# A change to a kernel

A Trainium2 kernel in raw Bass. Each change is traced through the code before it is run; then its result is given, and at the end why.

## The inputs

The reference program's inputs, by name, type and shape:

~~~text
x: float32 [4, 1024, 512]
cond_2048: float32 [4, 1024]
cond_1024: float32 [4, 512]
L0_cond_norm1_g: float32 [512]
L0_cond_norm1_b: float32 [512]
L0_cond_norm2_g: float32 [512]
L0_cond_norm2_b: float32 [512]
L0_cond_Wx: float32 [1024, 512]
L0_cond_bx: float32 [1024]
L0_cond_Wz: float32 [1024, 512]
L0_cond_bz: float32 [1024]
L0_cond_Wf: float32 [512, 1024]
L0_cond_bf: float32 [512]
L0_cond_Wada: float32 [1536, 1024]
L0_cond_bada: float32 [1536]
L0_cond_Wc1: float32 [1024, 1024]
L0_cond_bc1: float32 [1024]
L0_cond_Wc2: float32 [1024, 1024]
L0_cond_bc2: float32 [1024]
L0_cond_Wdbc1: float32 [96, 1024]
L0_cond_Wdt1: float32 [1024, 64]
L0_cond_bdt1: float32 [1024]
L0_cond_Alog1: float32 [1024, 16]
L0_cond_Dp1: float32 [1024]
L0_cond_Wdbc2: float32 [96, 1024]
L0_cond_Wdt2: float32 [1024, 64]
L0_cond_bdt2: float32 [1024]
L0_cond_Alog2: float32 [1024, 16]
L0_cond_Dp2: float32 [1024]
~~~

## The kernel

This version passes the check below. Parts that the changes do not touch are left out, as marked.

~~~python
import concourse.bass as bass
from concourse import mybir
from contextlib import ExitStack
fp32 = mybir.dt.float32
ALU = mybir.AluOpType
ACT = mybir.ActivationFunctionType
B, S, D, E, N, R = 4, 1024, 512, 1024, 16, 64
P = 128
TC = 512
NC = B * S // TC
DT = D // P
ET = E // P
KE = E // P
TB = TC // P
NG = 4
GR = N // NG
RD = R + 2 * N
# ... lines 18 to 24 stand in the diff
class Count:
    def __init__(self, b, i, per_b, per_i, c):
        self.b, self.i, self.per_b, self.per_i, self.c = b, i, per_b, per_i, c
    def __add__(self, o):
        if isinstance(o, int):
            return Count(self.b, self.i, self.per_b, self.per_i, self.c + o)
        return Count(self.b, self.i, self.per_b + o.per_b, self.per_i + o.per_i, self.c + o.c)
    def __sub__(self, o):
        return self + o * -1
    def __mul__(self, k):
        return Count(self.b, self.i, self.per_b * k, self.per_i * k, self.c * k)
    __rmul__ = __mul__
    def value(self):
        assert self.c >= 0 and self.per_b >= 0 and self.per_i >= 0
        v = self.c
        if self.per_i:
            v = self.i * self.per_i + v
        if self.per_b:
            v = self.b * self.per_b + v
        return v
def value(x):
    return x if isinstance(x, int) else x.value()
def setup_kernel(nc, t, scratch):
    with ExitStack() as ctx:
        def sb(name, shape):
            return ctx.enter_context(nc.sbuf_tensor(name, shape, fp32))
        def sem(name):
            return ctx.enter_context(nc.semaphore(name))
        gate = t["gate"]
        ident = t["ident"]
        xn2 = sb("xn2", [P, NC * TB, D])
        wada = xn2[:, 0:24, :].rearrange("p a d -> p (a d)").rearrange("p (k m) -> p k m", k=KE)
        wz = sb("wz", [P, KE, D])
        gs = sb("gs", [P, B, 2, D])
        wct = sb("wct", [P, 2, KE, P])
        wcz = sb("wcz", [P, 2, D])
        wczt = sb("wczt", [P, 2, D])
        xin = sb("xin", [P, 2, TB, D])
# ... lines 63 to 68 left out
        par = sb("par", [P, 2, ET, NP_])
# ... lines 70 to 83 left out
        c_in, wada_in, rows_in, fold_in, cols_in = (sem(n) for n in
                                                    ("c_in", "wada_in", "rows_in", "fold_in", "cols_in"))
        wct_in = [sem(f"wct_in{j}") for j in range(2)]
        id_ready, gs_out, gs_in, par_out = (sem(n) for n in ("id_ready", "gs_out", "gs_in", "par_out"))
        cc_step, silu_ready, ada_mm, row_step, par_ready = (sem(n) for n in (
            "cc_step", "silu_ready", "ada_mm", "row_step", "par_ready"))
        gate_ready, fold_mm, wcz_ready, bcz_ready, wczt_mm, wczt_ready = (sem(n) for n in (
            "gate_ready", "fold_mm", "wcz_ready", "bcz_ready", "wczt_mm", "wczt_ready"))
        proj_ready, bias_ready, bias_mm = (sem(n) for n in ("proj_ready", "bias_ready", "bias_mm"))
        wcz_out = [sem(f"wcz_out{j}") for j in range(2)]
        x_in = [sem(f"x_in{j}") for j in range(2)]
        stats_step, ve_ready, rs_ready, n0_ready, n1_ready, x1_ready, xsk_ready, n2_ready, xsk_out = (
            sem(n) for n in ("stats_step", "ve_ready", "rs_ready", "n0_ready", "n1_ready", "x1_ready",
                             "xsk_ready", "n2_ready", "xsk_out"))
        xnt_mm, xnt_ready, dbc_mm, dbo_ready = (sem(n) for n in (
            "xnt_mm", "xnt_ready", "dbc_mm", "dbo_ready"))
        xnt_out = [sem(f"xnt_out{j}") for j in range(2)]
        dbo_out = [sem(f"dbo_out{j}") for j in range(2)]
# ... lines 102 to 104 left out
        def _(sp):
            sp.dma_start(ct[:], t["cT"]).then_inc(c_in, 16)
            for n, (src, m) in enumerate((("g1", 0), ("b1", 0), ("bada", 0), ("bada", 1))):
                sp.dma_start(rows[:, n, :], t[src][m * D:(m + 1) * D].partition_broadcast(B)).then_inc(rows_in, 16)
# ... lines 109 to 111 left out
            sp.dma_start(par[:], t["par"]).then_inc(fold_in, 16)
# ... lines 113 to 115 left out
            def gain_round_trip():
                sp.wait_ge(row_step, 4)
                sp.dma_start(scratch["gs"], rows[:, 4:6, :]).then_inc(gs_out, 16)
                sp.wait_ge(gs_out, 16)
                sp.dma_start(gs[:].rearrange("p b m d -> p (b m d)"),
                             scratch["gs"].rearrange("b m d -> (b m d)").partition_broadcast(P)).then_inc(gs_in, 16)
            for f in range(NF):
# ... lines 123 to 127 left out
                if f >= 3:
                    g = f - 3
                    sp.wait_ge(wczt_ready, g + 1)
                    sp.dma_start(scratch["wz"][g], wczt[:, g % 2, :]).then_inc(wcz_out[g % 2], 16)
            for g in range(NF - 3, NF):
                sp.wait_ge(wczt_ready, g + 1)
                sp.dma_start(scratch["wz"][g], wczt[:, g % 2, :]).then_inc(wcz_out[g % 2], 16)
            sp.wait_ge(par_ready, 2)
            sp.wait_ge(bcz_ready, NF)
            sp.dma_start(scratch["par"].rearrange("f p n -> p f n"),
                         par[:].rearrange("p a e n -> p (a e) n")).then_inc(par_out, 16)
            for c in range(NC):
                for r in ([c, NC] if c == NC - 2 else [c]):
                    if r == c:
                        sp.wait_ge(xnt_ready, DT * (c + 1))
                    sp.dma_start(scratch["xn"][r], xnt[:, c % 2]).then_inc(xnt_out[c % 2], 16)
                for d in range(2):
                    sp.wait_ge(dbo_ready, 2 * c + d + 1)
                    for r in ([c, NC] if c == NC - 2 else [c]):
                        sp.dma_start(scratch["dl"][d, r], dbo[0:R, d, :]).then_inc(dbo_out[d], 16)
                        sp.dma_start(scratch["bc"][d, r], dbo[R:RD, d, :]).then_inc(dbo_out[d], 16)
# ... lines 149 to 154 left out
        def _(pool):
            nc.gpsimd.memset(mhalf[:], -0.5)
            nc.gpsimd.memset(ident[:], 0.0).then_inc(id_ready, 1)
# ... lines 158 to 164 left out
            with pool.Fori(0, NC // 2) as b:
                for k in range(2):
                    c = 2 * b + k
                    for half in range(2):
                        pool.wait_ge(ve_ready, 2 * c + half + 1)
                        nc.gpsimd.tensor_tensor(rs[:], ve[:], mhalf[:], ALU.pow).then_inc(rs_ready, 1)
                        if half == 0:
                            for j in range(TB):
                                pool.wait_ge(n1_ready, TB * c + j + 1)
                                nc.gpsimd.tensor_tensor(xin[:, k, j, :], xin[:, k, j, :], shift[:],
                                                        ALU.add).then_inc(x1_ready, 1)
# ... lines 176 to 181 left out
                    pool.dma_start(scratch["xs"][c], xsk[:]).then_inc(xsk_out, 16)
# ... lines 183 to 188 left out
        def _(act):
# ... lines 190 to 192 left out
            nc.scalar.activation(cc[:], cc[:], ACT.Exp, scale=-1.0).then_inc(cc_step, 1)
            act.wait_ge(cc_step, 2)
            nc.scalar.activation(cc[:], cc[:], ACT.Ln, bias=1.0).then_inc(cc_step, 1)
            act.wait_ge(cc_step, 3)
            nc.scalar.activation(cc[:], cc[:], ACT.Exp, scale=-1.0).then_inc(cc_step, 1)
            act.wait_ge(fold_in, 64)
            nc.scalar.activation(par[:, :, :, PA:PA + N].rearrange("p a e n -> p (a e) n"),
                                 par[:, :, :, PA:PA + N].rearrange("p a e n -> p (a e) n"),
                                 ACT.Exp).then_inc(par_ready, 1)
            for f in range(NF + 1):
                if f < NF:
# ... lines 204 to 206 left out
                    nc.scalar.activation(wcz[:, f % 2, :], ps[f % 2][:], ACT.Copy).then_inc(wcz_ready, 1)
                    act.wait_ge(bias_mm, f + 1)
                    bcz = par[:, f // ET, f % ET, PBZ:PBZ + 1]
                    nc.scalar.activation(bcz, ps[4][:, f:f + 1], ACT.Identity, bias=bcz).then_inc(bcz_ready, 1)
                if f >= 1:
# ... lines 212 to 214 left out
                    nc.scalar.activation(wczt[:, (f - 1) % 2, :], ps[2 + (f - 1) % 2][:], ACT.Copy).then_inc(wczt_ready, 1)
            act.wait_ge(cols_in, 64)
            for c in range(NC):
# ... lines 218 to 220 left out
                for d in range(DT):
                    act.wait_ge(xnt_mm, DT * c + d + 1)
                    nc.scalar.activation(xnt[:, c % 2, d, :], ps[d][:], ACT.Identity, scale=cols[:, 0, d:d + 1],
                                         bias=cols[:, 1, d:d + 1]).then_inc(xnt_ready, 1)
        @block.vector
        def _(dve):
            dve.wait_ge(c_in, 16)
            nc.vector.tensor_scalar(cc[:], ct[:], LOW, None, ALU.max).then_inc(cc_step, 1)
            dve.wait_ge(cc_step, 4)
            nc.vector.tensor_tensor(ct[:], ct[:], cc[:], ALU.mult).then_inc(silu_ready, 1)
            dve.wait_ge(par_ready, 1)
            nc.vector.tensor_scalar(par[:, :, :, PA:PA + N].rearrange("p a e n -> p (a e) n"),
                                    par[:, :, :, PA:PA + N].rearrange("p a e n -> p (a e) n"),
                                    -1.0, None, ALU.mult).then_inc(par_ready, 1)
            dve.wait_ge(ada_mm, 3)
            dve.wait_ge(rows_in, 64)
            nc.vector.scalar_tensor_tensor(out=rows[:, 3, :], in0=ps[1][0:B, :], scalar=1.0, in1=rows[:, 3, :],
                                           op0=ALU.add, op1=ALU.add).then_inc(row_step, 1)
            nc.vector.tensor_tensor(rows[:, 2, :], ps[0][0:B, :], rows[:, 2, :], ALU.add).then_inc(row_step, 1)
            dve.wait_ge(row_step, 2)
            nc.vector.tensor_tensor(rows[:, 4, :], rows[:, 0, :], rows[:, 3, :], ALU.mult)
            nc.vector.tensor_tensor(rows[:, 1, :], rows[:, 1, :], rows[:, 3, :], ALU.mult).then_inc(row_step, 1)
            dve.wait_ge(row_step, 3)
            nc.vector.tensor_tensor(rows[:, 5, :], rows[:, 1, :], rows[:, 2, :], ALU.add).then_inc(row_step, 1)
            dve.wait_ge(cols_in, 64)
            for d in range(DT):
                nc.vector.tensor_scalar(gate[:, :, d], ps[7][:, d * B:(d + 1) * B], cols[:, 2, d:d + 1], None,
                                        ALU.add).then_inc(gate_ready, 1)
            dve.wait_ge(gs_in, 16)
            def normalise(c, b, k):
                for half in range(2):
# ... lines 252 to 262 left out
                    nc.vector.tensor_scalar(ve[:], mv[:, :, 1], EPS, None, ALU.add).then_inc(ve_ready, 1)
                    dve.wait_ge(rs_ready, 2 * c + half + 1)
                    for j in range(TB):
                        if half == 0:
                            nc.vector.tensor_scalar(xin[:, k, j, :], xin[:, k, j, :], mv[:, j, 0:1], rs[:, j:j + 1],
                                                    ALU.subtract, ALU.mult).then_inc(n0_ready, 1)
                        else:
                            nc.vector.tensor_scalar(xn2[:, bass.ds(TB * c + j, 1), :], xin[:, k, j, :], mv[:, j, 0:1],
                                                    rs[:, j:j + 1], ALU.subtract, ALU.mult).then_inc(n2_ready, 1)
                    if half == 0:
                        for j in range(TB):
                            dve.wait_ge(n0_ready, TB * c + j + 1)
                            nc.vector.tensor_tensor(xin[:, k, j, :], xin[:, k, j, :], gs[:, bass.ds(b, 1), 0, :],
                                                    ALU.mult).then_inc(n1_ready, 1)
# ... lines 277 to 280 left out
            for d in range(2):
                dve.wait_ge(wczt_mm, ET * (d + 1))
                nc.vector.tensor_copy(wproj[:, d].rearrange("p a r -> p (a r)"), ps[5 + d][:, 0:DT * RD]).then_inc(proj_ready, 1)
            nc.vector.tensor_copy(dbias[:], ps[7][0:RD, 32:34]).then_inc(bias_ready, 1)
            dve.wait_ge(bias_ready, 1)
            for c in range(NC):
                for d in range(2):
# ... lines 288 to 290 left out
                    nc.vector.tensor_scalar(dbo[:, d, :], ps[4 + d][0:RD, :], dbias[:, d:d + 1], None,
                                            ALU.add).then_inc(dbo_ready, 1)
        @block.tensor
        def _(pe):
# ... lines 295 to 325 left out
            pe.wait_ge(gate_ready, DT)
# ... lines 327 to 343 left out
            for c in range(NC):
                pe.wait_ge(n2_ready, TB * (c + 1))
                for d in range(DT):
                    if c >= 1:
                        pe.wait_ge(xnt_ready, DT * (c - 1) + d + 1)
                    for j in range(TB):
                        last = nc.tensor.matmul(ps[d][:, j * P:(j + 1) * P], xn2[:, TB * c + j, d * P:(d + 1) * P],
                                                ident[:], start=True, stop=True, is_transpose=True)
                    last.then_inc(xnt_mm, 1)
                pe.wait_ge(xnt_ready, DT * (c + 1))
                pe.wait_ge(proj_ready, 2)
                for d in range(2):
                    if c >= 1:
                        pe.wait_ge(dbo_ready, 2 * (c - 1) + d + 1)
                    for k in range(DT):
                        last = nc.tensor.matmul(ps[4 + d][0:RD, :], wproj[:, d, k, :], xnt[:, c % 2, k, :],
                                                start=(k == 0), stop=(k == DT - 1))
                    last.then_inc(dbc_mm, 1)
def ssm_kernel(nc, t, scratch):
    with ExitStack() as ctx:
        def sb(name, shape):
            return ctx.enter_context(nc.sbuf_tensor(name, shape, fp32))
        def sem(name):
            return ctx.enter_context(nc.semaphore(name))
        gate, ident = t["gate"], t["ident"]
        bcb = sb("bcb", [P, 2, GR, NG, TC])
        decay = sb("decay", [P, 2, NG, TC])
        state = sb("state", [P, GR, NG, TC])
        xn = sb("xn", [P, 2, DT, TC])
# ... lines 373 to 408 stand in the diff
                    return Count(b, i, per_b, per_i if n in (1, 2) else 0, c)
                self.b, self.s = count(1, 0, 0), s
                self.first, self.last = n == 0, n == ET - 1
                self.j = n % 2
                self.backward = s >= 2
                tile = count(0, 2, n)
                pair = count(0, 1, n // 2)
# ... lines 416 to 431 stand in the diff
            with eng.Fori(0, B) as b:
                for s in range(SEGS):
                    unit(Unit(b, s, None, 0))
                    with eng.Fori(0, (ET - 2) // 2) as i:
                        unit(Unit(b, s, i, 1))
                        unit(Unit(b, s, i, 2))
# ... lines 438 to 449 stand in the diff
                sp.dma_start(dl[:, s % 2, :], scratch["dl"][s // 2, chunk]).then_inc(xn_in[s % 2], 16)
            def load_row_group(which, chunk, s, g):
                rows = scratch["bc"][s // 2, chunk, N * which + NG * g:N * which + NG * (g + 1), :]
# ... lines 453 to 481 stand in the diff
                if x.last:
                    for g in range(GR):
                        for which, used in ((0, dbu_ready), (1, prod_ready)):
                            sp.wait_ge(used, value(GR * x.q + g + 1))
# ... lines 486 to 499 stand in the diff
                sp.wait_ge(c_in[g], 16 * (SEGS * B + 1))
# ... lines 501 to 536 stand in the diff
                        pe.wait_ge(y_read, value(x.q + 1))
                        for k in range(TB):
                            nc.tensor.matmul(yps[x.j][:, k * P:(k + 1) * P], ud[:, x.j, k * P:(k + 1) * P], ident[:],
                                             start=(k == 0), stop=False, is_transpose=True, skip_group_check=True)
                    pe.wait_ge(prod_ready, value(GR * x.q + g + 1))
                    for n in range(NG):
                        for k in range(TB):
                            last = nc.tensor.matmul(yps[x.j][:, k * P:(k + 1) * P], state[:, g, n, k * P:(k + 1) * P],
# ... lines 545 to 564 stand in the diff
                            last = nc.tensor.matmul(ops[d][:, k * P:(k + 1) * P], xskip[:, k, d * P:(d + 1) * P],
                                                    ident[:], start=(k == 0), stop=False, is_transpose=True,
# ... lines 567 to 589 stand in the diff
                    if g == 0:
                        act.wait_ge(delta_ready, value(x.q + 1))
                    act.wait_ge(scanned, value(GR * x.q + g + 1))
                    for n in range(NG):
                        m = NG * g + n
# ... lines 595 to 633 stand in the diff
                                            du[:, x.j:x.j + 1, :].broadcast_to([P, NG, TC]),
                                            ALU.mult).then_inc(dbu_ready, 1)
            units(pool, unit)
        @block.vector
# ... lines 638 to 672 stand in the diff
                                                   in1=res[:, d, :], op0=ALU.mult, op1=ALU.add).then_inc(res_ready, 1)
# ... lines 674 to 721 stand in the diff
def build(nc, t):
    with ExitStack() as ctx:
        scratch = {
            "gs": nc.dram_tensor("gs_s", (B, 2, D), fp32).ap(),
            "wz": nc.dram_tensor("wz_s", (2 * ET, P, D), fp32).ap(),
            "par": nc.dram_tensor("par_s", (2 * ET, P, NP_), fp32).ap(),
            "xn": nc.dram_tensor("xn_s", (NC + 1, P, DT, TC), fp32).ap(),
# ... lines 729 to 735 stand in the diff
        setup_kernel(nc, t, scratch)
        ssm_kernel(nc, t, scratch)
def kernel(**inputs):
    import numpy as np
    import concourse.bacc as bacc
    from concourse.bass_utils import run_bass_kernel_spmd
    a = {k.replace("L0_cond_", ""): np.asarray(v) for k, v in inputs.items()}
    def tiles(m):
        return m.reshape(m.shape[0] // P, P, *m.shape[1:]).swapaxes(0, 1)
    x = a["x"]
    xc = x.reshape(NC, TB, P, D).transpose(0, 2, 1, 3)
    par = np.concatenate([np.concatenate([
        tiles(a[f"Alog{d}"]),
        *(tiles(a[n].reshape(E, 1)) for n in (f"bc{d}", f"bdt{d}", f"Dp{d}", "bx"))], axis=2)[:, None]
        for d in (1, 2)], axis=1)
    arrays = {
        "x": np.concatenate([xc, xc[:2]]),
        "xT": x.reshape(B, 2, TC, DT, P).transpose(0, 1, 4, 3, 2).reshape(NC, P, DT, TC),
        "cT": tiles(a["cond_2048"].T).reshape(P, KE * B),
        "wadaT": tiles(a["Wada"].T),
        "g1": a["norm1_g"], "b1": a["norm1_b"], "bada": a["bada"], "bf": a["bf"],
        "g2": a["norm2_g"].reshape(DT, P).T, "b2": a["norm2_b"].reshape(DT, P).T,
        "bgate": a["bada"][2 * D:].reshape(DT, P).T,
        "Wz": tiles(a["Wz"]), "bz": a["bz"].reshape(KE, P).T,
        "wcT": np.concatenate([a[f"Wc{d}"].reshape(ET, P, KE, P).transpose(0, 3, 2, 1) for d in (1, 2)]),
        "wdbcT": np.stack([tiles(a[f"Wdbc{d}"].T) for d in (1, 2)], axis=1),
        "wdtT": np.concatenate([a[f"Wdt{d}"].reshape(ET, P, R).transpose(0, 2, 1) for d in (1, 2)]),
        "wxT": a["Wx"].reshape(ET, P, DT, P).transpose(0, 3, 2, 1).reshape(ET, P, D),
        "wfT": a["Wf"].T.reshape(ET, P, D),
        "par": par,
# ... lines 766 to 768 left out
    for name, v in arrays.items():
        v = np.ascontiguousarray(v)
        feed[f"in_{name}"] = v
        t[name] = nc.dram_tensor(f"in_{name}", v.shape, mybir.dt.from_np(v.dtype), kind="ExternalInput").ap()
    t["out"] = nc.dram_tensor("out_t", (NC, P, DT, TC), fp32, kind="ExternalOutput").ap()
# ... lines 774 to 776 left out
~~~

## The check

Each version is built for the chip and then run in the instruction-level simulator with its race detector on. The run must end, and the outputs must be finite and agree with the reference within bounds. A version can fail by a data race, a semaphore race, a deadlock, NaN or inf, wrong values, a read of memory that it has not written, or a refusal by the build. The simulator fills memory that was never written with NaN and refuses most reads of bytes that still belong to an earlier tile.

## Change 1, to the kernel above

~~~diff
--- before.py
+++ after.py
@@ -18,7 +18,6 @@
 SEGS = 4
 HALF = [0, 1, 1, 0]
 UPB = SEGS * ET
-BIG = 30.0
 LOW = -40.0
 EPS = 1e-5
 PA, PBZ, PBD, PDP, PBX, NP_ = 0, N, N + 1, N + 2, N + 3, N + 4
@@ -373,36 +372,38 @@
         dl = sb("dl", [R, 2, TC])
         wzs = sb("wzs", [P, 2, D])
         wdt = sb("wdt", [R, 2, P])
-        wx = sb("wx", [P, 2, D])
-        wf = sb("wf", [P, 2, D])
+        wtail = sb("wtail", [P, 2, D])
         par = sb("upar", [P, 2, NP_])
         u, delta, du, ud = (sb(n, [P, 2, TC]) for n in ("u", "delta", "du", "ud"))
         soft = sb("soft", [P, TC])
-        mx, sig, act_mx = (sb(n, [P, TC]) for n in ("mx", "sig", "act_mx"))
-        ysum = sb("ysum", [P, TC])
-        yout, yfwd, ygate = (sb(n, [P, 2, TC]) for n in ("yout", "yfwd", "ygate"))
+        mx, sig = (sb(n, [P, TC]) for n in ("mx", "sig"))
+        ym = sb("ym", [P, 2, 2, TC])
+        ygate = sb("ygate", [P, 2, TC])
         xskip = sb("xskip", [P, TB, D])
         res = sb("res", [P, DT, TC])
         carry = sb("carry", [P, ET * N])
-        first_state = sb("first_state", [P, N])
+        first_state = sb("first_state", [P, 2, N])
         yps = [ctx.enter_context(nc.psum_tensor(f"yps{j}", [P, TC], fp32)) for j in range(2)]
         zps = ctx.enter_context(nc.psum_tensor("zps", [P, TC], fp32))
         dps = ctx.enter_context(nc.psum_tensor("dps", [P, TC], fp32))
         ops = [ctx.enter_context(nc.psum_tensor(f"ops{d}", [P, TC], fp32)) for d in range(DT)]
-        unit_in, tail_in, xn_in, yfwd_in, yout_out = ([sem(f"{n}{j}") for j in range(2)] for n in (
-            "unit_in", "tail_in", "xn_in", "yfwd_in", "yout_out"))
+        unit_in, tail_in, xn_in, ym_in, ym_out = ([sem(f"{n}{j}") for j in range(2)] for n in (
+            "unit_in", "tail_in", "xn_in", "ym_in", "ym_out"))
         b_in = [sem(f"b_in{g}") for g in range(GR)]
         c_in = [sem(f"c_in{g}") for g in range(GR)]
         xskip_in, res_in, res_out = sem("xskip_in"), sem("res_in"), sem("res_out")
-        z_mm, d_mm, mx_mm, group_done, tr_mm, wf_mm, init_mm = (sem(n) for n in (
-            "z_mm", "d_mm", "mx_mm", "group_done", "tr_mm", "wf_mm", "init_mm"))
-        u_ready, exp_step, soft_ready, ud_ready, decay_ready, mx_ready, sig_step, sig_ready = (sem(n) for n in (
-            "u_ready", "exp_step", "soft_ready", "ud_ready", "decay_ready", "mx_ready", "sig_step", "sig_ready"))
-        xc_ready, delta_ready, du_ready, scanned, prod_ready, y_read, clamp_ready, act_ready, y_ready, res_ready = (
-            sem(n) for n in ("xc_ready", "delta_ready", "du_ready", "scanned", "prod_ready", "y_read",
+        z_mm, d_mm, group_done, tr_mm, tail_mm, init_mm = (sem(n) for n in (
+            "z_mm", "d_mm", "group_done", "tr_mm", "tail_mm", "init_mm"))
+        u_ready, d_read, soft_step, soft_ready, ud_ready, decay_ready, mx_ready, sig_step, sig_ready = (
+            sem(n) for n in ("u_ready", "d_read", "soft_step", "soft_ready", "ud_ready", "decay_ready",
+                             "mx_ready", "sig_step", "sig_ready"))
+        delta_ready, du_ready, scanned, prod_ready, y_read, clamp_ready, act_ready, y_ready, res_ready = (
+            sem(n) for n in ("delta_ready", "du_ready", "scanned", "prod_ready", "y_read",
                              "clamp_ready", "act_ready", "y_ready", "res_ready"))
         carried, saved, dbu_ready = sem("carried"), sem("saved"), sem("dbu_ready")
         block = ctx.enter_context(nc.Block())
+        def done(count):
+            return value(count + 1)
         class Unit:
             def __init__(self, b, s, i, n):
                 def count(per_b, per_i, c):
@@ -416,16 +417,17 @@
                 self.tile = tile
                 self.q = tile + count(UPB, 0, s * ET)
                 self.qs = pair + count(UPB // 2, 0, s * (ET // 2))
+                self.f = tile + count(2 * ET, 0, s * ET)
                 self.v = tile + count(2 * ET, 0, (s - 2) * ET)
-                self.vs = pair + count(ET, 0, (s - 2) * (ET // 2))
                 self.w = count(2, 0, s - 2)
-                self.seg = count(SEGS, 0, s)
-                self.stored = pair + count(ET, 0, 0)
+                self.direction = count(2, 0, s // 2)
                 self.next_tile = count(0, 0, 0) if self.last else tile + 1
                 self.next_s = (s + 1) % SEGS if self.last else s
                 self.next_qs = self.qs + self.j
                 self.prev_s = s - 1 if self.first else s
                 self.has_prev = not (self.first and s == 0)
+                self.prev_forward = self.has_prev and self.prev_s < 2
+                self.prev_backward = self.has_prev and self.prev_s >= 2
                 self.prev_tile = count(0, 0, ET - 1) if self.first else tile - 1
                 self.prev_qs = self.qs - (1 - self.j)
         def units(eng, unit):
@@ -438,12 +440,14 @@
                     unit(Unit(b, s, None, ET - 1))
         @block.sync
         def _(sp):
+            sp.sem_inc(res_out, 16)
             def row(count):
                 v = value(count)
                 return v if isinstance(v, int) else sp.snap(v)
-            def load_unit(j, tile):
+            def load_unit_weights(j, tile):
                 sp.dma_start(wzs[:, j, :], scratch["wz"][tile]).then_inc(unit_in[j], 16)
                 sp.dma_start(wdt[:, j, :], t["wdtT"][tile]).then_inc(unit_in[j], 16)
+            def load_unit_parameters(j, tile):
                 sp.dma_start(par[:, j, :], scratch["par"][tile]).then_inc(unit_in[j], 16)
             def load_tokens(chunk, s):
                 sp.dma_start(xn[:, s % 2], scratch["xn"][chunk]).then_inc(xn_in[s % 2], 16)
@@ -453,29 +457,30 @@
                 sp.dma_start(bcb[:, which, g].rearrange("p n t -> p (n t)"),
                              rows.rearrange("n t -> (n t)").partition_broadcast(P)
                              ).then_inc((b_in, c_in)[which][g], 16)
-            load_unit(0, 0)
+            load_unit_weights(0, 0)
+            load_unit_parameters(0, 0)
             load_tokens(0, 0)
             for g in range(GR):
                 for which in range(2):
                     load_row_group(which, 0, 0, g)
             def unit(x):
                 next_row = row(x.next_tile + (x.next_s // 2) * ET)
-                if x.backward:
-                    tile = row(x.tile)
+                tile = row(x.tile)
                 if x.first or x.last:
                     chunk, before = row(x.b * 2 + HALF[x.s]), row(x.b * 2 + HALF[x.s - 1])
                     nxt = row(x.b * 2 + (HALF[x.s + 1] if x.s < SEGS - 1 else 2))
-                sp.wait_ge(decay_ready, value(GR * x.q))
-                load_unit(1 - x.j, next_row)
-                if x.backward:
-                    if not (x.first and x.s == 2):
-                        sp.wait_ge(wf_mm, value(x.v - 1))
-                    load_tail(x.j, tile)
+                sp.wait_ge(decay_ready, done(GR * x.q))
+                load_unit_weights(1 - x.j, next_row)
+                if x.prev_forward:
+                    sp.wait_ge(mx_ready, done(x.f))
+                load_unit_parameters(1 - x.j, next_row)
+                sp.wait_ge(tail_mm, done(x.q if x.first and x.s == 0 else x.q - 1))
+                sp.dma_start(wtail[:, x.j, :], t["wfT" if x.backward else "wxT"][tile]).then_inc(tail_in[x.j], 16)
                 if x.first:
                     sp.wait_ge(z_mm, value(x.q + 2))
                     load_tokens(nxt, (x.s + 1) % SEGS)
                     if x.backward:
-                        sp.wait_ge(init_mm, value(x.w))
+                        sp.wait_ge(init_mm, done(x.w))
                         sp.dma_start(xskip[:], scratch["xs"][chunk]).then_inc(xskip_in, 16)
                     if x.s == 3:
                         store_result(before, x.w)
@@ -486,14 +491,11 @@
                             load_row_group(which, nxt, (x.s + 1) % SEGS, g)
                     if x.s == 3:
                         store_result(chunk, x.w + 1)
-            def load_tail(j, tile):
-                sp.dma_start(wx[:, j, :], t["wxT"][tile]).then_inc(tail_in[j], 16)
-                sp.dma_start(wf[:, j, :], t["wfT"][tile]).then_inc(tail_in[j], 16)
             def store_result(chunk, segments):
-                sp.wait_ge(res_ready, value(DT * segments))
+                sp.wait_ge(res_ready, done(DT * segments))
                 sp.dma_start(t["out"][chunk], res[:]).then_inc(res_out, 16)
             units(sp, unit)
-            sp.wait_ge(res_out, 16 * 2 * B)
+            sp.wait_ge(res_out, 16 * (2 * B + 1))
             sp.wait_ge(xn_in[0], 32 * (2 * B + 1))
             for g in range(GR):
                 sp.wait_ge(b_in[g], 16 * (SEGS * B + 1))
@@ -501,36 +503,40 @@
         @block.tensor
         def _(pe):
             pe.sem_inc(group_done, GR)
-            def prepare_z(j, s, q, qs, b_seg):
+            for s in (tail_mm, init_mm, tr_mm):
+                pe.sem_inc(s, 1)
+            def prepare(j, s, q, qs, b_seg):
                 pe.wait_ge(unit_in[j], value(48 * (qs + 1)))
                 pe.wait_ge(xn_in[s % 2], value(32 * (b_seg + 1)))
-                pe.wait_ge(delta_ready, value(q))
+                pe.wait_ge(d_read, done(q))
                 nc.tensor.matmul(dps[:], wdt[:, j, :], dl[:, s % 2, :], start=True, stop=True).then_inc(d_mm, 1)
                 for k in range(DT):
                     last = nc.tensor.matmul(zps[:], wzs[:, j, k * P:(k + 1) * P], xn[:, s % 2, k, :],
                                             start=(k == 0), stop=(k == DT - 1))
                 last.then_inc(z_mm, 1)
-            def transpose_y(v):
-                pe.wait_ge(mx_ready, value(v + 1))
+            def transpose_y(j, q):
+                pe.wait_ge(y_read, value(q + 3))
                 for k in range(TB):
-                    last = nc.tensor.matmul(zps[:, k * P:(k + 1) * P], ysum[:, k * P:(k + 1) * P], ident[:],
+                    last = nc.tensor.matmul(zps[:, k * P:(k + 1) * P], ym[:, j, 0, k * P:(k + 1) * P], ident[:],
                                             start=True, stop=True, is_transpose=True)
                 last.then_inc(tr_mm, 1)
-            def project(j, v, stop):
-                pe.wait_ge(y_ready, value(v + 1))
+            def project(j, v, qs, stop):
+                pe.wait_ge(tail_in[j], value(16 * (qs + 1)))
+                pe.wait_ge(y_ready, done(v + 1))
                 for d in range(DT):
-                    last = nc.tensor.matmul(ops[d][:], wf[:, j, d * P:(d + 1) * P], ygate[:, j, :],
+                    last = nc.tensor.matmul(ops[d][:], wtail[:, j, d * P:(d + 1) * P], ygate[:, j, :],
                                             start=False, stop=stop, skip_group_check=True)
-                last.then_inc(wf_mm, 1)
+                last.then_inc(tail_mm, 1)
             def unit(x):
-                pe.wait_ge(u_ready, value(x.q + 1))
-                if x.backward and not (x.first and x.s == 2):
-                    pe.wait_ge(mx_ready, value(x.v))
-                    pe.wait_ge(y_ready, value(x.v - 1))
+                pe.wait_ge(u_ready, done(x.q + 1))
                 if x.first and x.s == 0:
-                    pe.wait_ge(y_ready, value(2 * ET * x.b))
+                    pe.wait_ge(y_ready, done(2 * ET * x.b))
+                elif x.prev_forward:
+                    pe.wait_ge(mx_ready, done(x.f))
+                else:
+                    pe.wait_ge(y_ready, done(x.v - 1))
                 pairs = x.b * 2 + (x.s // 2) if not x.last else x.b * 2 + ((x.s + 1) // 2)
-                prepare_z(1 - x.j, x.next_s, x.q + 1, x.next_qs, pairs)
+                prepare(1 - x.j, x.next_s, x.q + 1, x.next_qs, pairs)
                 for g in range(GR):
                     if g == 0:
                         pe.wait_ge(ud_ready, value(x.q + 1))
@@ -545,20 +551,20 @@
                                                     ident[:], start=False, stop=(g == GR - 1 and n == NG - 1),
                                                     is_transpose=True, skip_group_check=True)
                     last.then_inc(group_done, 1)
-                    if g == 0 and x.backward:
-                        pe.wait_ge(tail_in[x.j], value(32 * (x.vs + 1)))
-                        pe.wait_ge(u_ready, value(x.q + 2))
+                    if g == 0 and (x.prev_backward or not x.backward):
+                        pe.wait_ge(u_ready, done(x.q + 2))
+                    if g == 0 and x.prev_backward:
+                        transpose_y(1 - x.j, x.q - 1)
+                    if g == 0 and not x.backward:
+                        pe.wait_ge(tail_in[x.j], value(16 * (x.qs + 1)))
                         for k in range(DT):
-                            last = nc.tensor.matmul(zps[:], wx[:, x.j, k * P:(k + 1) * P], xn[:, x.s % 2, k, :],
+                            last = nc.tensor.matmul(zps[:], wtail[:, x.j, k * P:(k + 1) * P], xn[:, x.s % 2, k, :],
                                                     start=(k == 0), stop=(k == DT - 1))
-                        last.then_inc(mx_mm, 1)
-                    if g == 1 and x.prev_s >= 2 and x.has_prev:
-                        pe.wait_ge(y_read, value(x.q + 2))
-                        transpose_y(x.v)
-                    if g == 2 and x.prev_s >= 2 and x.has_prev:
-                        project(1 - x.j, x.v - 1, x.first)
+                        last.then_inc(tail_mm, 1)
+                    if g == 1 and x.prev_backward:
+                        project(1 - x.j, x.v - 1, x.prev_qs, x.first)
                 if x.first and x.backward:
-                    pe.wait_ge(res_ready, value(DT * x.w))
+                    pe.wait_ge(res_ready, done(DT * x.w))
                     pe.wait_ge(xskip_in, value(16 * (x.w + 1)))
                     for d in range(DT):
                         for k in range(TB):
@@ -567,23 +573,31 @@
                                                     skip_group_check=True)
                     last.then_inc(init_mm, 1)
                 if x.last and x.s == 3:
-                    pe.wait_ge(y_read, value(x.q + 3))
-                    transpose_y(x.v)
-                    project(x.j, x.v, True)
-            prepare_z(0, 0, 0, 0, 0)
+                    transpose_y(x.j, x.q)
+                    project(x.j, x.v, x.qs, True)
+            prepare(0, 0, 0, 0, 0)
             units(pe, unit)
         @block.scalar
         def _(act):
-            def prepare(j, q, qs):
+            nc.scalar.preload_act_table_set("natural_log_exp_and_others")
+            for s in (d_read, u_ready, decay_ready, mx_ready):
+                act.sem_inc(s, 1)
+            for j in range(2):
+                act.sem_inc(ym_out[j], 16)
+            def start_delta(j, q, qs):
                 act.wait_ge(unit_in[j], value(48 * (qs + 1)))
-                act.wait_ge(xc_ready, value(q + 1))
-                nc.scalar.activation(soft[:], soft[:], ACT.Exp).then_inc(exp_step, 1)
-                act.wait_ge(exp_step, value(q + 1))
-                nc.scalar.activation(soft[:], soft[:], ACT.Ln, bias=1.0).then_inc(soft_ready, 1)
+                act.wait_ge(d_mm, value(q + 1))
+                nc.scalar.activation(soft[:], dps[:], ACT.Abs, bias=par[:, j, PBD:PBD + 1]).then_inc(soft_step, 1)
+                nc.scalar.activation(delta[:, j, :], dps[:], ACT.Relu, bias=par[:, j, PBD:PBD + 1]).then_inc(d_read, 1)
+            def finish_soft(j, q):
+                act.wait_ge(soft_step, value(2 * q + 1))
+                nc.scalar.activation(soft[:], soft[:], ACT.Exp, scale=-1.0).then_inc(soft_step, 1)
                 act.wait_ge(z_mm, value(q + 1))
                 nc.scalar.activation(u[:, j, :], zps[:], ACT.Identity, bias=par[:, j, PBZ:PBZ + 1]).then_inc(u_ready, 1)
-                act.wait_ge(u_ready, value(q + 1))
-                act.wait_ge(group_done, value(GR * q))
+                act.wait_ge(soft_step, value(2 * q + 2))
+                nc.scalar.activation(soft[:], soft[:], ACT.Ln, bias=1.0).then_inc(soft_ready, 1)
+                act.wait_ge(u_ready, done(q + 1))
+                act.wait_ge(group_done, value(GR * q + 1))
                 nc.scalar.activation(ud[:, j, :], u[:, j, :], ACT.Copy, scale=par[:, j, PDP:PDP + 1]).then_inc(ud_ready, 1)
             def unit(x):
                 for g in range(GR):
@@ -595,39 +609,52 @@
                         last = nc.scalar.activation(decay[:, g % 2, n, :], delta[:, x.j, :], ACT.Exp,
                                                     scale=par[:, x.j, PA + m:PA + m + 1])
                     last.then_inc(decay_ready, 1)
+                    if g == 0:
+                        act.wait_ge(decay_ready, done(GR * x.q))
+                        start_delta(1 - x.j, x.q + 1, x.next_qs)
                     if g == 1:
-                        prepare(1 - x.j, x.q + 1, x.next_qs)
+                        finish_soft(1 - x.j, x.q + 1)
                         if x.backward:
-                            act.wait_ge(yout_out[x.j], value((x.stored + (ET // 2 if x.s == 2 else 0) + 1) * 16))
-                            act.wait_ge(y_read, value(x.q + 1))
-                            act.dma_start(yfwd[:, x.j, :], scratch["y"][HALF[x.s], value(x.tile)]).then_inc(yfwd_in[x.j], 16)
+                            act.wait_ge(ym_out[x.j], value(16 * (x.b * ET + ET + 1)))
+                            if not (x.first and x.s == 2):
+                                act.wait_ge(y_ready, done(x.v - 1))
+                            act.dma_start(ym[:, x.j], scratch["ym"][HALF[x.s], value(x.tile)]).then_inc(ym_in[x.j], 16)
                     if g == 1 and x.last and x.backward:
-                        act.wait_ge(res_out, value(16 * x.w))
+                        act.wait_ge(res_out, value(16 * (x.w + 1)))
                         act.dma_start(res[:], t["xT"][value(x.b * 2 + HALF[x.s])]).then_inc(res_in, 16)
-                    if g == 2 and x.backward:
-                        act.wait_ge(mx_mm, value(x.v + 1))
-                        act.wait_ge(act_ready, value(x.v))
-                        nc.scalar.activation(mx[:], zps[:], ACT.Identity, bias=par[:, x.j, PBX:PBX + 1]).then_inc(mx_ready, 1)
-                if x.has_prev and x.prev_s < 2:
+                    if g == 2 and x.prev_forward:
+                        if x.prev_s == 0:
+                            act.wait_ge(y_ready, done(2 * ET * x.b))
+                        act.wait_ge(ym_out[1 - x.j], value(16 * (x.prev_qs - x.b * ET + 1)))
+                        act.wait_ge(group_done, value(GR * (x.q + 1)))
+                        act.wait_ge(y_read, value(x.q + 1))
+                        nc.scalar.activation(ym[:, 1 - x.j, 0, :], yps[1 - x.j][:], ACT.Copy).then_inc(y_read, 1)
+                        act.wait_ge(clamp_ready, value(x.f))
+                        nc.scalar.activation(sig[:], sig[:], ACT.Exp, scale=-1.0).then_inc(sig_step, 1)
+                        act.wait_ge(sig_step, value(2 * x.f - 1))
+                        nc.scalar.activation(sig[:], sig[:], ACT.Ln, bias=1.0).then_inc(sig_step, 1)
+                        act.wait_ge(sig_step, value(2 * x.f))
+                        nc.scalar.activation(sig[:], sig[:], ACT.Exp, scale=-1.0).then_inc(sig_ready, 1)
+                if x.prev_forward:
                     act.wait_ge(y_read, value(x.q + 2))
-                    act.dma_start(scratch["y"][HALF[x.prev_s], value(x.prev_tile)],
-                                  yout[:, 1 - x.j, :]).then_inc(yout_out[1 - x.j], 16)
-                if x.backward:
-                    act.wait_ge(clamp_ready, value(x.v + 1))
-                    nc.scalar.activation(sig[:], sig[:], ACT.Exp, scale=-1.0).then_inc(sig_step, 1)
-                    act.wait_ge(sig_step, value(2 * x.v + 1))
-                    nc.scalar.activation(sig[:], sig[:], ACT.Ln, bias=1.0).then_inc(sig_step, 1)
-                    act.wait_ge(sig_step, value(2 * x.v + 2))
-                    nc.scalar.activation(sig[:], sig[:], ACT.Exp, scale=-1.0).then_inc(sig_ready, 1)
-            nc.scalar.preload_act_table_set("natural_log_exp_and_others")
-            prepare(0, 0, 0)
+                    act.wait_ge(act_ready, done(x.f))
+                    act.dma_start(scratch["ym"][HALF[x.prev_s], value(x.prev_tile)],
+                                  ym[:, 1 - x.j]).then_inc(ym_out[1 - x.j], 16)
+                if not x.backward:
+                    act.wait_ge(tail_mm, done(x.q + 1))
+                    act.wait_ge(act_ready, done(x.f))
+                    nc.scalar.activation(mx[:], zps[:], ACT.Identity, bias=par[:, x.j, PBX:PBX + 1]).then_inc(mx_ready, 1)
+            start_delta(0, 0, 0)
+            finish_soft(0, 0)
             units(act, unit)
+            for j in range(2):
+                act.wait_ge(ym_out[j], 16 * (ET * B + 1))
         @block.gpsimd
         def _(pool):
             def unit(x):
                 for g in range(GR):
                     if g == 0:
-                        pool.wait_ge(du_ready, value(x.q + 1))
+                        pool.wait_ge(du_ready, done(x.q + 1))
                     pool.wait_ge(b_in[g], value(16 * (x.b * SEGS + x.s + 1)))
                     pool.wait_ge(group_done, value(GR * x.q + g + 1))
                     nc.gpsimd.tensor_tensor(state[:, g], bcb[:, 0, g],
@@ -638,35 +665,26 @@
         def _(dve):
             dve.sem_inc(scanned, 2)
             dve.sem_inc(y_read, 2)
-            def clamp_delta(j, q, qs):
-                dve.wait_ge(unit_in[j], value(48 * (qs + 1)))
-                dve.wait_ge(d_mm, value(q + 1))
-                nc.vector.tensor_scalar(soft[:], dps[:], par[:, j, PBD:PBD + 1], BIG, ALU.add, ALU.min).then_inc(xc_ready, 1)
+            for s in (du_ready, act_ready, y_ready, res_ready, carried):
+                dve.sem_inc(s, 1)
             def finish_delta(j, q):
                 dve.wait_ge(soft_ready, value(q + 1))
-                nc.vector.scalar_tensor_tensor(out=delta[:, j, :], in0=dps[:], scalar=par[:, j, PBD:PBD + 1],
-                                               in1=soft[:], op0=ALU.add, op1=ALU.max).then_inc(delta_ready, 1)
+                nc.vector.tensor_tensor(delta[:, j, :], delta[:, j, :], soft[:], ALU.add).then_inc(delta_ready, 1)
             def finish_du(j, q):
                 dve.wait_ge(delta_ready, value(q + 1))
-                dve.wait_ge(u_ready, value(q + 1))
+                dve.wait_ge(u_ready, done(q + 1))
                 nc.vector.tensor_tensor(du[:, j, :], delta[:, j, :], u[:, j, :], ALU.mult).then_inc(du_ready, 1)
-            def read_y(j, s, q, qs, v, b):
+            def sum_y(j, q, qs, b):
                 dve.wait_ge(group_done, value(GR * (q + 2)))
-                if s < 2:
-                    dve.wait_ge(yout_out[j], value(16 * (qs - b * ET)))
-                    nc.vector.tensor_copy(yout[:, j, :], yps[j][:]).then_inc(y_read, 1)
-                else:
-                    dve.wait_ge(yfwd_in[j], value(16 * (qs - b * ET - ET + 1)))
-                    dve.wait_ge(tr_mm, value(v))
-                    nc.vector.tensor_tensor(ysum[:], yps[j][:], yfwd[:, j, :], ALU.add).then_inc(y_read, 1)
-                    dve.wait_ge(sig_ready, value(v + 1))
-                    nc.vector.tensor_tensor(act_mx[:], mx[:], sig[:], ALU.mult).then_inc(act_ready, 1)
-            def gate_y(j, v):
-                dve.wait_ge(act_ready, value(v + 1))
-                dve.wait_ge(tr_mm, value(v + 1))
-                nc.vector.tensor_tensor(ygate[:, j, :], zps[:], act_mx[:], ALU.mult).then_inc(y_ready, 1)
-            def results(b, w, v):
-                dve.wait_ge(wf_mm, value(v))
+                dve.wait_ge(ym_in[j], value(16 * (qs - b * ET - ET + 1)))
+                dve.wait_ge(y_read, value(q + 2))
+                nc.vector.tensor_tensor(ym[:, j, 0, :], yps[j][:], ym[:, j, 0, :], ALU.add).then_inc(y_read, 1)
+            def gate_y(j, v, tails):
+                dve.wait_ge(tr_mm, done(v + 1))
+                dve.wait_ge(tail_mm, done(tails))
+                nc.vector.tensor_tensor(ygate[:, j, :], zps[:], ym[:, j, 1, :], ALU.mult).then_inc(y_ready, 1)
+            def results(b, w, tails):
+                dve.wait_ge(tail_mm, done(tails))
                 dve.wait_ge(res_in, value(16 * (w + 1)))
                 for d in range(DT):
                     nc.vector.scalar_tensor_tensor(out=res[:, d, :], in0=ops[d][:], scalar=gate[:, bass.ds(value(b), 1), d],
@@ -674,48 +692,71 @@
             def unit(x):
                 step = -1 if x.backward else 1
                 second = x.s % 2 == 1
-                odd = x.b * (2 * ET) + x.tile + (x.s // 2) * ET
-                if second:
-                    nc.vector.tensor_copy(first_state[:], carry[:, bass.ds(value(x.tile * N), N)]).then_inc(carried, 1)
-                    dve.wait_ge(carried, value(odd + 1))
-                for g in range(GR):
-                    dve.wait_ge(decay_ready, value(GR * x.q + g + 1))
-                    dve.wait_ge(dbu_ready, value(GR * x.q + g + 1))
-                    for n in range(NG):
-                        m = NG * g + n
-                        h = state[:, g, n, ::step]
-                        last = nc.vector.tensor_tensor_scan(h, decay[:, g % 2, n, ::step], h,
-                                                            first_state[:, m:m + 1] if second else 0.0,
-                                                            ALU.mult, ALU.add)
-                    last.then_inc(scanned, 1)
-                    if g == 0:
-                        clamp_delta(1 - x.j, x.q + 1, x.next_qs)
-                    if g == 1:
-                        finish_delta(1 - x.j, x.q + 1)
-                    if g == 1 and x.has_prev:
-                        read_y(1 - x.j, x.prev_s, x.q - 1, x.prev_qs, x.v - 1 if x.prev_s >= 2 else None, x.b)
-                    if g == 1:
-                        finish_du(1 - x.j, x.q + 1)
-                    if g == 2 and x.backward:
-                        dve.wait_ge(mx_ready, value(x.v + 1))
-                        nc.vector.tensor_scalar(sig[:], mx[:], LOW, None, ALU.max).then_inc(clamp_ready, 1)
+                firsts = x.direction * ET + x.tile
+                def scan(g, n):
+                    m = NG * g + n
+                    h = state[:, g, n, ::step]
+                    return nc.vector.tensor_tensor_scan(h, decay[:, g % 2, n, ::step], h,
+                                                        first_state[:, x.j, m:m + 1] if second else 0.0,
+                                                        ALU.mult, ALU.add)
+                def save_carry(g):
+                    edge = 0 if x.backward else TC - 1
+                    dve.wait_ge(scanned, value(GR * x.q + g + 3))
+                    if x.first and g == 0:
+                        dve.wait_ge(carried, done(ET * x.direction))
+                    nc.vector.tensor_copy(carry[:, bass.ds(value(x.tile * N + NG * g), NG)],
+                                          state[:, g, :, edge]).then_inc(saved, 1)
+                def product(g):
+                    dve.wait_ge(c_in[g], value(16 * (x.b * SEGS + x.s + 1)))
                     dve.wait_ge(scanned, value(GR * x.q + g + 3))
                     if not second:
-                        edge = 0 if x.backward else TC - 1
-                        nc.vector.tensor_copy(carry[:, bass.ds(value(x.tile * N + NG * g), NG)],
-                                              state[:, g, :, edge]).then_inc(saved, 1)
-                        dve.wait_ge(saved, value(odd * GR + g + 1))
-                    dve.wait_ge(c_in[g], value(16 * (x.b * SEGS + x.s + 1)))
+                        dve.wait_ge(saved, value(firsts * GR + g + 1))
                     nc.vector.tensor_tensor(state[:, g], state[:, g], bcb[:, 1, g], ALU.mult).then_inc(prod_ready, 1)
-                    if g == 2 and x.has_prev and x.prev_s >= 2:
-                        gate_y(1 - x.j, x.v - 1)
+                if second:
+                    dve.wait_ge(carried, done(firsts + 1))
+                for g in range(GR):
+                    dve.wait_ge(decay_ready, done(GR * x.q + g + 1))
+                    dve.wait_ge(dbu_ready, value(GR * x.q + g + 1))
+                    scan(g, 0)
+                    if g > 0 and not second:
+                        save_carry(g - 1)
+                    for n in range(1, NG):
+                        last = scan(g, n)
+                    last.then_inc(scanned, 1)
+                    if g == 0 and x.prev_forward:
+                        dve.wait_ge(mx_ready, done(x.f))
+                        dve.wait_ge(act_ready, done(x.f - 1))
+                        nc.vector.tensor_scalar(sig[:], mx[:], LOW, None, ALU.max).then_inc(clamp_ready, 1)
+                    if g == 1 and x.prev_backward:
+                        sum_y(1 - x.j, x.q - 1, x.prev_qs, x.b)
+                    if g == 2:
+                        finish_delta(1 - x.j, x.q + 1)
+                        if x.prev_backward:
+                            gate_y(1 - x.j, x.v - 1, x.q - 2)
+                        finish_du(1 - x.j, x.q + 1)
+                    if g == 3 and x.prev_forward:
+                        if x.prev_s == 0:
+                            dve.wait_ge(y_ready, done(2 * ET * x.b))
+                        dve.wait_ge(ym_out[1 - x.j], value(16 * (x.prev_qs - x.b * ET + 1)))
+                        dve.wait_ge(sig_ready, value(x.f))
+                        nc.vector.tensor_tensor(ym[:, 1 - x.j, 1, :], mx[:], sig[:], ALU.mult).then_inc(act_ready, 1)
+                    if g > 0:
+                        product(g - 1)
+                if x.next_s % 2 == 1:
+                    later = x.b * 2 + x.next_s // 2
+                    dve.wait_ge(saved, value((later * ET + x.next_tile + 1) * GR))
+                    dve.wait_ge(scanned, value(GR * x.q + 2))
+                    nc.vector.tensor_copy(first_state[:, 1 - x.j, :],
+                                          carry[:, bass.ds(value(x.next_tile * N), N)]).then_inc(carried, 1)
+                if not second:
+                    save_carry(GR - 1)
+                product(GR - 1)
                 if x.first and x.s == 3:
-                    results(x.b, x.w - 1, x.v)
+                    results(x.b, x.w - 1, x.q)
                 if x.last and x.s == 3:
-                    read_y(x.j, x.s, x.q, x.qs, x.v, x.b)
-                    gate_y(x.j, x.v)
-                    results(x.b, x.w, x.v + 1)
-            clamp_delta(0, 0, 0)
+                    sum_y(x.j, x.q, x.qs, x.b)
+                    gate_y(x.j, x.v, x.q - 1)
+                    results(x.b, x.w, x.q + 1)
             finish_delta(0, 0)
             finish_du(0, 0)
             units(dve, unit)
@@ -729,7 +770,7 @@
             "dl": nc.dram_tensor("dl_s", (2, NC + 1, R, TC), fp32).ap(),
             "bc": nc.dram_tensor("bc_s", (2, NC + 1, 2 * N, TC), fp32).ap(),
             "xs": nc.dram_tensor("xs_s", (NC, P, TB, D), fp32).ap(),
-            "y": nc.dram_tensor("y_s", (2, ET, P, TC), fp32).ap(),
+            "ym": nc.dram_tensor("ym_s", (2, ET, P, 2, TC), fp32).ap(),
         }
         t["gate"] = ctx.enter_context(nc.sbuf_tensor("gate", [P, B, DT], fp32))
         t["ident"] = ctx.enter_context(nc.sbuf_tensor("ident", [P, P], fp32))
~~~

### Trace

1. Hunks in order.
 - `BIG` goes.
 - SBUF: `wx`, `wf` become `wtail`; `act_mx`, `ysum`, `yout`, `yfwd` become `ym [P,2,2,TC]`; `first_state` gets two slots. Semaphores are renamed, and `done(count)` is count+1.
 - `Unit` gains `f`, `direction`, `prev_forward`, `prev_backward`.
 - sync: unit loads are split and `wtail` is loaded for every unit.
 - tensor: `prepare` waits on `d_read`; the x projection runs in forward units; y transpose and output projection run one unit late.
 - scalar: softplus becomes Relu(x)+Ln(1+Exp(-|x|)); silu moves to the next unit; `ym` is stored and loaded.
 - vector: products and carries run one group late; `first_state` is prefetched.
 - DRAM: `y` becomes `ym [2,ET,P,2,TC]`.

2. Seeds. `done(n)` needs +1 on each semaphore. Seeded: tail_mm, init_mm, tr_mm by pe; d_read, u_ready, decay_ready, mx_ready by act; du_ready, act_ready, y_ready, res_ready, carried by dve; res_out by sp +16; ym_out by act +16. Every `done` wait names one of these. `clamp_ready`, `sig_ready`, `sig_step`, `soft_*`, `delta_ready`, `saved` use plain values. `group_done` is seeded with GR=4 and `scanned`, `y_read` with 2, as before. The seeds and later increments of each come from one engine, except y_read: dve seeds 2, then act increments for forward and dve for backward.

3. Do y_read's two writers race? Each first waits `y_read >= q+2` (act: `value(x.q + 1)` with x.q=q+1), so increments are chained. For q=0, x.q=1: act waits 2, met by the seed, and goes to 3. The pe wait at g=0 of unit q, `y_read >= q+1`, means yps[j] of unit q-2 is read: q=2 needs 3. The chain closes it.

4. Softplus in flight. `start_delta` at g=0 of unit q writes `soft` by Abs and `delta[1-j]` by Relu from dps. Who still reads `soft`? `finish_delta` for unit q in unit q-1 reads it. The guard is act's `delta_ready >= done(q)=q+1` at g=0. delta[1-j] of unit q-1 is read by act decay Exp of q-1 and by du. The act line `decay_ready >= done(GR*x.q)` settles the decays; du(q-1) was issued before du(q) on dve, and the next finish_du waits are in program order. Does act know du(q-1) completed? Act waits scanned 4q+1, an increment of dve's g=2 scan in unit q-1, reached after finish_du(q-1) in unit q-2. Further, pool's dbu for q-1 waited du_ready, scans waited dbu_ready. Closed. The pe `dps` reuse waits d_read done(q): Relu is issued after Abs on the strictly in-order ACT; Relu's completion suffices under ordered completion, and the old code made comparable single-increment claims with `last.then_inc`.

5. soft_step: per q, Abs gives 2q+1 and Exp 2q+2. Exp waits 2q+1, Ln waits 2q+2. Abs of q+1 comes after `delta_ready`, which follows soft_ready. Then `finish_delta` waits only `soft_ready >= q+1` and reads delta from Relu, which act issued before Exp, u and Ln. Act's own Relu precedes Ln in the FIFO, but is its completion known to dve? `finish_soft` waits z_mm(q+1), which pe issues after d_mm, and `u_ready done(q+1)` after Ln. Completion of Ln covers the earlier Relu in the engine's strict FIFO queue. Closed by that order.

6. par buffers. The parameters load into par[1-j] in unit q; the prior user is unit q-1. Readers: decays of q-1 (`decay_ready >= done(4q)`), the PBD and PBZ bias reads and ud of q-1 (earlier on act), and for a forward q-1 the mx bias PBX, guarded by `mx_ready >= done(x.f)`. Unit s=0, tile 1: f=1, one mx is done. At the first backward unit (s=2, tile 0), f=16b+16, all forward mx done. For s=3 f is unused. Closed. Weights: wdt and wzs of q-1 were read by d_mm and z_mm before decay. z_mm(q-1) precedes u_ready, precedes du, precedes decay. Closed.

7. wtail slot. Load in unit q into wtail[j]; the prior user is unit q-2. tail_mm counts: forward unit q raises it in unit q; backward unit q raises it in unit q+1 by project, except the last unit of s=3, which raises it in itself. At forward q, completed real counts needed: q-1 (units 0..q-2). The wait is `done(q-1)`, met and sufficient when counts are ordered by unit. At first, s=0: `done(q)`, all earlier, including the last project. q=0 gives value 1, the seed. At q=1, done(0). Order check at the forward-to-backward turn, unit 16: forward counts 16 after unit 15; wait done(15). Unit 18 needs project(16), done in unit 17: total 17=done count q-1=17. Closed. `x.q - 1` for s=0 non-first tiles is nonnegative: tile 1 gives 0.

8. tail_in: one DMA of 16 per unit, forward waits `16*(qs+1)`, qs=pair count per slot. Project uses prev_qs. unit_in stays 48 per load. Could unit_in's parts from different units mix? par of q+1 waits mx; the next load to the same slot is two units later. prepare waits 48*(qs+1); slot loads of the next unit need decay of that unit. Closed. Does tail_in satisfy one DMA at a time per slot? The second waits tail_mm of the first, which waited tail_in. Closed.

9. pe zps order. In unit q: prepare for q+1 writes zps after u_ready done(q+1) and after the prior reader: forward previous → `mx_ready done(f)`; for a backward previous, `y_ready done(v-1)`. At s=2 tile 0, prev_forward holds: mx done(16). At s=2 tile 1, the else branch: v=1, done(0). Zps was read by u only in unit 16: no transpose there. Good. At s=0, first, b≥1: done(16b): all gates. After g=0, `u_ready done(q+2)` then transpose or x projection. At s=2 tile 0, no transposition. Good. At s=3, last: after g=1 project of the previous, then transpose_y(x.j,x.q) waits y_read q+3. Zps prior reader is gate of v-1: project waited y_ready. And u(q+1): waited at g=0. Good. At s=0 b=1, z for unit 32 was prepared in unit 31 and u read: x projection at g=0 of 32 waits u(33). Good.

10. Deadlock of forward x projection: pe at g=0 needs u_ready(q+2), i.e. act's finish_soft at g=1, whose u waits z_mm(q+1). Act at g=1 first needs `scanned >= 4q+2` (decays). dve scan g=0 done gives 4q+3 with seeds. Group 1's decay waits seeds plus q earlier: 2+4q. OK. Act finish_soft then needs `group_done >= 4(q+1)+1`, i.e. seed 4 plus group 0 of unit q and all earlier. pe raises it after group 0 before waiting on u. u is issued before that wait. Fine. group 0 on pe waits prod_ready 4q+1; dve product(0) now comes in its g=1 iteration after scans of group 1 and, for prev_backward, sum_y.

11. dve g=1, unit q: scans wait decay_ready for g=1: act g=1 decays precede finish_soft. But act at g=0 runs start_delta, waiting d_mm(q+2 count), which pe's prepare gives after `mx_ready done(f)`. mx of the previous forward unit is issued at end of act's unit q-1. Good. dve's sum_y at g=1 waits `group_done >= 4((q-1)+2)=4q+4`: all groups of q-1, from products in unit q-1; fine. It waits ym_in for unit q-1, loaded at act's g=1 of q-1. Fine. transposition on pe at g=0 after group 0 waits y_read (q-1)+3 = sum_y: before product(0). Fine. dve g=2: scan waits decays g=2: act g=2 waits scanned 4q+3, then decays. Act's end of g=1: finish_soft needs group_done 4(q+1)+1, which needs product(0) in dve g=1. Satisfied. Decay slot g%2: decay g=2 overwrites slot 0 after scan g=0. Then finish_delta waits soft_ready, given in act g=1. gate_y waits tr_mm. Fine.

12. Act g=2, forward previous: waits `group_done >= 4(q+1)`, all of q-1; then clamp_ready f, dve g=0; sig_step; sig_ready. dve g=3 waits sig_ready f after scans of g=3, which need act's g=3 decays after that. Fine. `mx` reuse: act at end of unit q waits act_ready done(f): product of previous forward, dve g=3. Fine. At end act waits y_read and act_ready, then DMA. The clamp of unit q: `act_ready done(f-1)`, sig's reader. f-1 ≥ 0. Fine.

13. sig counts: clamp_ready f; sig_step two per unit; waits 2f-1, 2f for f=1: 1, 2. Good. Act's overwrite of `ym[1-j,0]` guarded by `ym_out`: prev_qs - b*ET+1 times 16; seed 16. For b=0, prev_qs=0: 16 seed. Per batch 8 stores per slot (16 forward units); prev_qs at b gives b*16 + pair, minus 8b = 8b+pair, +1 with the seed. Good. At load: 16*(8b+8+1), all this batch's stores to that slot. At s=2 tile 0, j=0: the store of unit 15 is slot 1, but slot 0's stores (unit 14) came earlier. At j=1, unit 17: unit 15's store was issued at end of unit 16. Good. DRAM reads: unit 16 slot-0 tile from HALF[2]=1, written by unit 8 slot 0. Same parity. HALF[3]=0: same.

14. ym load into slot j in backward unit q: the prior use is unit q-2's gate: `y_ready done(v-1)`: v-1 gates. Does that also cover transposition's read? The gate waited tr_mm. At s=2 tile 0, the prior user is unit 14 stored, ym_out covers. For tile 1 of s=2, done(0); unit 15 store covered. Good. The b≥1, prev_s==0 forward write waits done(16b). Good.

15. DRAM store after load across batches: batch b+1 stores to `ym` rows loaded in batch b. Act's g=2 wait `y_ready done(16b)` implies all loads landed. Good. `x.prev_s==0` only is enough, as s=1 follows.

16. Carry and first_state. In s=1 tile k the carry is read from first_state prefetched in unit q-1's end. `later = 2b + next_s//2`; wait saved `(later*ET + next_tile + 1)*4`. For s=0 last: next_tile=0 → 4(16b+1), in plain saved counts. saved counts: firsts*4+g+1, with firsts = direction*8+tile, direction=2b+s//2. Good. At s=0 last unit (tile 7), carry tile 0 was saved already. first_state[1-j] reader is scans of unit q-1; the wait `scanned >= 4q+2` is all earlier. Good. In the loop bodies next_s equals s, static. `carried done(firsts+1)` in second: direction*8+tile+1 copies. Good. save_carry first g=0 waits carried done(8*direction): earlier reads of carry finished. Each later save of a tile follows. Good.

17. save_carry(g-1) after scan(g,0): waits scanned `4q+(g-1)+3`, group g-1's last scan. Product(g-1) waits saved firsts*4+g. Good. `state[:, g, :, edge]` stays within dim 0. scans within a group touch disjoint tiles. Pool dbu overwrites state[g] on group_done. Good.

18. du: pool g=0 `du_ready done(q)`: seed 1 + q = q+1, the value that the old line waited without a seed. Old wait was `q+1` where count du(0..q). `done(x.q + 1)` is printed as the new line: q+2 with seed. Good. du[1-j] overwritten in unit q at g=2: prior reader dbu of q-1, all scanned. Good. u[1-j] overwritten by act at g=1 of q: readers du(q-1), ud(q-1) complete. ud[1-j] overwritten after group_done 4(q+1)+1: reader is pe transposition of unit q-1 group 0; count seeds 4 + 4q + 1 covers it. Good.

19. results at x.first s=3: `results(b, w-1, x.q)`, tail_mm done(q): project of unit q-1 happens at pe g=1 of this unit. res_in loaded at previous last. Act's load waits `res_out 16*(w+1)`, seed included. store_result waits res_ready done(DT*segments). At s=3 first, store(before, x.w): w = 2b+1 segments. Good. sp order at x.first s=3: after `init_mm done(w)`, xskip load, store. pe init at first backward waits res_ready done(DT*w), dve results at unit end; sp's xskip load precedes the store. No cycle. xskip of s=2: init_mm done(2b). ops: init after project at g=1 of the same unit. At s=3: results read ops, then init. Good.

20. gate_y `tail_mm done(tails)`: gate of unit q-1 uses q-2, meaning projects 0..q-3, for ygate[1-j] last read by project of q-3. Counts: q-2 real. For s=2 tile 1, q=17: done(15), met. Last unit: q=31 passes q-1 → done(30): units 0..29; project(30) at g=1 gives 31. Good. final results: done(q+1). Good.

21. Waits on the sync queue: at the forward last unit sp waits dbu and prod, then loads groups. `sp.wait_ge(mx_ready, done(f))` in unit q needs act end of q-1: before that, act needs tail_mm of q-1, needing wtail from sp in unit q-1. Fine. sp issues wtail after `tail_mm done(q-1)`: in backward, project(q-2) is in pe unit q-1. For unit q=first s=0, done(q): from the tail of unit q-1. Preload of unit weights precedes it, but tail needs only unit q+0 parameters; pe prepare of q+0 was loaded a unit before. No cycle. Tokens: x projection reads xn[s%2] in each forward unit; `load_tokens(nxt,(s+1)%4)` at the first unit of s overwrites the other slot, guarded by `z_mm >= q+2`. The prior segment's last x projection, unit q-1, is issued on pe at its g=0, before prepare in unit q, whose z_mm is number q+2. In-order pe completion closes it.

22. Operand rules: Abs and Relu with a bias pointer; whether Abs and Relu sit in `natural_log_exp_and_others`: the Trainium skill's ScalarE page puts relu and abs in every set. Vector ops: finish_delta has SBUF inputs; sum_y has one PSUM input; gate likewise. All start at partition 0. `sp.sem_inc` on res_out, 16 then DMA +16: the seed is issued first on sp. Act waits on ym_out seeded by itself. Space: removed wx+wf (8 KiB), four [2,TC]-class buffers; ym adds 8 KiB against yout, yfwd, ysum, act_mx 12 KiB: shrinks, wtail 4 KiB.

23. Semaphore race on seeds: sem_inc and later increments from the same engine's completions; ym_out is seeded on the act sequencer before its DMAs. For tail_mm both on pe. `y_read` seed precedes dve work that act depends on. res_out seed on sp comes before its first store. Mixed ym_out DMA: two stores in flight on one slot? A store for unit q+2 follows act's ym_out wait. Closed. ym_in likewise: the next load waits y_ready, which followed ym_in.

24. End waits: ym_out 16*(8*4+1): seed plus 32 stores per slot. res_out 16*(2B+1). Agrees. The trailing prepared unit 128 reads next_row 0 and chunk NC, as before; act's start_delta, finish_soft and dve's finish_delta, finish_du all run for it. Its last sp loads of weights, parameters and tokens are waited by prepare, its row groups by sp's own end waits on b_in and c_in.

25. Forecast: no fault is established. The riskiest new access is act writing `ym[1-j,0]` from yps while stores, loads and the previous batch's gates use the slot; `act.wait_ge(ym_out[1 - x.j], ...)` together with `y_ready done(2 * ET * x.b)` closes it. The next is finish_delta reading Relu's output under `soft_ready`, resting on ACT's FIFO. A pass is expected.

Verdict before the run: it passes the check (chance of passing: 73 in 100).

### Result

The version passed the check.

## Why change 1 passed

A near version failed with a data race:

~~~text
RaceCondition: Single-core race (core 0)
WRITE(upar) without proper synchronization with prior op READ(upar) which is Activation instruction #114, but this WRITE is only synchronized with Activation instructions through #113. The current op is SDMA packets on HWDGE queue of SP (qSPDynamicHW) engines 0,1,2,3,4,5,6,7,8,9,10,11,12,13,14,15 (#114 on engine 0).
Prior Instruction I-4485 : ACT Activation wait:S[act_ready]>=R[Activation_tmp_4482] out=[dt.float32@mx_set:[[512, 128], [1, 512]]] in=[dt.float32@zps_set:[[512, 128], [1, 512]], dt.float32@upar_set+19:[[40, 128], [1, 1]], 1, 0] func=ActivationFunctionType.Identity  update:S[mx_ready]++1
[cut]
~~~

From that version to this one:

~~~diff
--- before.py
+++ after.py
@@ -445,7 +445,8 @@
                 v = value(count)
                 return v if isinstance(v, int) else sp.snap(v)
-            def load_unit(j, tile):
+            def load_unit_weights(j, tile):
                 sp.dma_start(wzs[:, j, :], scratch["wz"][tile]).then_inc(unit_in[j], 16)
                 sp.dma_start(wdt[:, j, :], t["wdtT"][tile]).then_inc(unit_in[j], 16)
+            def load_unit_parameters(j, tile):
                 sp.dma_start(par[:, j, :], scratch["par"][tile]).then_inc(unit_in[j], 16)
             def load_tokens(chunk, s):
@@ -457,5 +458,6 @@
                              rows.rearrange("n t -> (n t)").partition_broadcast(P)
                              ).then_inc((b_in, c_in)[which][g], 16)
-            load_unit(0, 0)
+            load_unit_weights(0, 0)
+            load_unit_parameters(0, 0)
             load_tokens(0, 0)
             for g in range(GR):
@@ -469,5 +471,8 @@
                     nxt = row(x.b * 2 + (HALF[x.s + 1] if x.s < SEGS - 1 else 2))
                 sp.wait_ge(decay_ready, done(GR * x.q))
-                load_unit(1 - x.j, next_row)
+                load_unit_weights(1 - x.j, next_row)
+                if x.prev_forward:
+                    sp.wait_ge(mx_ready, done(x.f))
+                load_unit_parameters(1 - x.j, next_row)
                 sp.wait_ge(tail_mm, done(x.q if x.first and x.s == 0 else x.q - 1))
                 sp.dma_start(wtail[:, x.j, :], t["wfT" if x.backward else "wxT"][tile]).then_inc(tail_in[x.j], 16)
~~~

The tightest access is the sync-queue reload of the unit parameters, which is not new; its last reader is. In unit q it writes `par[:, 1 - j]`, the slot unit q-1 used. When q-1 is forward, its last reader is now the tail's `nc.scalar.activation(mx[:], zps[:], ACT.Identity, bias=par[:, x.j, PBX:PBX + 1])`, which ACT issues after all of that unit's decays. `sp.wait_ge(decay_ready, done(GR * x.q))` covers the decays of q-1 but not that later read.

The near version's `load_unit` had only that wait. Its message names the pair: a write of `upar` against I-4485, an ACT Identity reading `upar_set+19` (PBX = N + 3 = 19), with the write "only synchronized with Activation instructions through #113" while the read is #114.

This version sends `wzs` and `wdt` under the old wait and puts `sp.wait_ge(mx_ready, done(x.f))` before `load_unit_parameters` when `x.prev_forward`. `mx_ready` is seeded with 1, so `done(x.f)` means f reads have finished, the one of q-1 included; at s=2, tile 0, f is 16b+16, all of the forward ones so far.

The rule, from the message and the code: a DMA overwrite of a slot that another engine reads must wait on an increment that proves the slot's last read complete, the last reader's own or a later one that covers it. On a chip the near version could replace the bias before ACT reads it (not run).

The trace in hindsight. Step 6 decided it: it lists PBX among the readers of the slot and closes it by `mx_ready >= done(x.f)` with the right counts. Step 25 ranked the `ym` write riskiest; the near run broke on `par`.

False words:
- Step 4, "`delta_ready >= done(q)=q+1`": the line is `value(x.q + 1)` and `delta_ready` has no seed; the number q+1 is right.
- Step 18, "pool g=0 `du_ready done(q)`": the line is `done(x.q + 1)`, q+2, as the step itself then says.
- Step 22, "four [2,TC]-class buffers": `yout` and `yfwd` are [P, 2, TC], `ysum` and `act_mx` [P, TC]; the 12 KiB total is right.
- Step 15, "`y_ready done(16b)`" for the stores of batch b+1: the line is `done(2 * ET * x.b)`, which in batch b+1 is done(16(b+1)); only that covers the loads of batch b, so the conclusion stands.

The pass settles for the simulator the Abs-before-Relu order of step 4, the Relu-before-Ln order of step 5 and the absence of deadlock.

To carry over. When a change moves the last read of a double-buffered slot later on its engine, check that the DMA reloading that slot waits on an increment that proves that read complete, the read's own or a later one that covers it, and not just on one of an earlier reader of the slot.
